# A change to a kernel

A Trainium2 kernel in Tile for eight cores. Each change is traced through the code before it is run; then its result is given, and at the end why.

## The inputs

From the reference program:

~~~python
kernel_name = 'mk_cond_resid_d4_seqx_r2_c4d35f'
~~~

The reference program's inputs, by name, type and shape, before any split over the cores:

~~~text
x: bfloat16 [16, 512, 512]
cond_1024: bfloat16 [16, 512]
L0_cond_W1: bfloat16 [512, 512]
L0_cond_b1: bfloat16 [512]
L0_cond_W2: bfloat16 [512, 512]
L0_cond_b2: bfloat16 [512]
L1_cond_Wx: bfloat16 [512, 512]
L1_cond_Wh: bfloat16 [512, 512]
L1_cond_b: bfloat16 [512]
L2_cond_W_f: bfloat16 [512, 512]
L2_cond_b_f: bfloat16 [512]
L2_cond_W_i: bfloat16 [512, 512]
L2_cond_b_i: bfloat16 [512]
L2_cond_W_h: bfloat16 [512, 512]
L2_cond_b_h: bfloat16 [512]
L3_cond_base_layer: bfloat16 [512, 512]
L3_cond_w1: bfloat16 [512, 512]
L3_cond_b1: bfloat16 [512]
L3_cond_w2: bfloat16 [512, 8192]
L3_cond_b2: bfloat16 [8192]
L3_cond_ln_g: bfloat16 [512]
L3_cond_ln_b: bfloat16 [512]
~~~

## The kernel

This version passes the check below.

~~~python
import contextlib
import numpy as np
import concourse.bass as bass
from concourse import mybir
from concourse.libnrt import (
    PhysicalAddress,
    get_dma_mask_from_physical,
    logical_to_physical_core_id,
)
from concourse.masks import make_identity
AF = mybir.ActivationFunctionType
ALU = mybir.AluOpType
AX = mybir.AxisListType
ET = mybir.EngineType
F32 = mybir.dt.float32
BF16 = mybir.dt.bfloat16
I32 = mybir.dt.int32
GROUPS = [list(range(8))]
S, D = 512, 512
K = 4
CH = 11
NCK = -(-S // CH)
SP_ = NCK * CH
WU = 12
EPS = 1e-8
TOL = 2.0 ** -7
def input_shard_spec():
    allc = ("core_a", "core_b", "hbm")
    return {
        "x": (allc, None, None),
        "L2_cond_W_f": (allc, None),
        "L2_cond_W_i": (allc, None),
        "L2_cond_W_h": (allc, None),
        "L3_cond_w2": (None, allc),
        "L3_cond_b2": (allc,),
    }
def kernel(tc, ins, outs):
    nc = tc.nc
    out = outs[0]
    V, A, G, T = nc.vector, nc.scalar, nc.gpsimd, nc.tensor
    es = contextlib.ExitStack()
    with es:
        es.enter_context(tc.manual_schedule(engines={ET.PE, ET.Activation, ET.DVE, ET.SP, ET.Pool}))
        pid = V.partition_id()
        const = es.enter_context(tc.tile_pool(name="const", bufs=1))
        work = es.enter_context(tc.tile_pool(name="work", bufs=2))
        psum = es.enter_context(tc.tile_pool(name="psum", bufs=4, space=bass.MemoryType.PSUM))
        rps_es = contextlib.ExitStack()
        rpsum = rps_es.enter_context(tc.tile_pool(name="rpsum", bufs=1, space=bass.MemoryType.PSUM))
        fps_es = contextlib.ExitStack()
        fpsum = fps_es.enter_context(tc.tile_pool(name="fpsum", bufs=2, space=bass.MemoryType.PSUM))
        early_es = contextlib.ExitStack()
        early = early_es.enter_context(tc.tile_pool(name="early", bufs=1))
        mine = [[const.tile([128, 512], BF16, name=f"mine{b}{q}") for q in range(K)] for b in range(2)]
        def ps(shape, dt=F32, name="ps"):
            return psum.tile(shape, dt, name=name, tag="ps")
        ident = const.tile([128, 128], BF16, name="ident")
        make_identity(nc, ident[:])
        vnA = ["L0_cond_b1", "L0_cond_b2"]
        vnB = ["L2_cond_b_f", "L2_cond_b_i", "L2_cond_b_h", "L3_cond_b1", "L3_cond_ln_g", "L3_cond_ln_b"]
        vrowA = early.tile([len(vnA) * K, 128], BF16, name="vrowA")
        vrowC = early.tile([K, 128], BF16, name="vrowC")
        vrowB = early.tile([len(vnB) * K, 128], BF16, name="vrowB")
        c16 = early.tile([16, 512], BF16, name="c16")
        A.dma_start(out=c16[:], in_=ins["cond_1024"][:, :])
        for i, (e, n) in enumerate(zip((nc.sync, A), vnA)):
            e.dma_start(out=vrowA[i * K:(i + 1) * K, :], in_=ins[n].rearrange("(k p) -> k p", p=128))
        A.dma_start(out=vrowC[:], in_=ins["L1_cond_b"].rearrange("(k p) -> k p", p=128))
        for i, n in enumerate(vnB):
            G.dma_start(out=vrowB[i * K:(i + 1) * K, :], in_=ins[n].rearrange("(k p) -> k p", p=128))
        def wload(name, pool=None):
            w = (pool or early).tile([128, K, 512], BF16, name="w_" + name)
            nc.sync.dma_start(out=w[:], in_=ins[name].rearrange("(k p) n -> p k n", p=128))
            return w
        W1 = wload("L0_cond_W1")
        W2 = wload("L0_cond_W2")
        xs = [early.tile([128, K, 512], BF16, name=f"xr{b}") for b in range(2)]
        nc.sync.dma_start(out=xs[0][:], in_=ins["x"][0].rearrange("(k p) d -> p k d", p=128))
        Wx = wload("L1_cond_Wx")
        nc.sync.dma_start(out=xs[1][:], in_=ins["x"][1].rearrange("(k p) d -> p k d", p=128))
        Wh = wload("L1_cond_Wh", const)
        wg = early.tile([64, 3, 512], BF16, name="wg")
        for i, n in enumerate(("f", "i", "h")):
            nc.sync.dma_start(out=wg[:, i, :], in_=ins["L2_cond_W_" + n][:, :])
        w1 = wload("L3_cond_w1")
        w2 = early.tile([128, K, 1024], BF16, name="w2")
        nc.sync.dma_start(out=w2[:], in_=ins["L3_cond_w2"].rearrange("(k p) n -> p k n", p=128))
        b2 = early.tile([128, 8], BF16, name="b2")
        nc.sync.dma_start(out=b2[:], in_=ins["L3_cond_b2"].rearrange("(p r) -> p r", r=8))
        base = wload("L3_cond_base_layer", const)
        zer = early.tile([128, 512], BF16, name="zer")
        V.memset(zer[:], 0.0)
        ones_f = const.tile([128, 1], F32, name="ones_f")
        V.memset(ones_f[:], 1.0)
        eps_t = const.tile([128, 2], F32, name="eps_t")
        V.memset(eps_t[:, 0:1], EPS)
        V.memset(eps_t[:, 1:2], EPS * EPS)
        mhalf = early.tile([16, 1], F32, name="mhalf")
        V.memset(mhalf[:], -0.5)
        sink = early.tile([1, 1], F32, name="sink")
        A.activation(sink[:], eps_t[0:1, 0:1], AF.Sigmoid)
        ident2 = const.tile([128, 128], BF16, name="ident2")
        G.tensor_scalar(ident2[:], ident[:], 2.0, None, ALU.mult)
        x1 = [const.tile([128, K, SP_], BF16, name=f"x1_{b}") for b in range(2)]
        xw = [const.tile([128, K, WU + SP_], BF16, name=f"xw{b}") for b in range(2)]
        LCs = [const.tile([128, 513], F32, name=f"LC{m}") for m in range(K)]
        for m in range(K):
            G.memset(LCs[m][:, 0:1], 0.0)
        x2 = [const.tile([128, K, SP_], BF16, name=f"x2_{b}") for b in range(2)]
        hs = [const.tile([128, CH, K, NCK], BF16, name=f"hs{b}") for b in range(2)]
        warm = [early.tile([128, WU, K, NCK], BF16, name=f"warm{b}") for b in range(2)]
        for b in range(2):
            G.memset(x1[b][:, :, S:], 0.0)
            G.memset(xw[b][:, :, 0:WU], 0.0)
            G.memset(xw[b][:, :, WU + S:], 0.0)
            G.memset(warm[b][:, WU - CH - 1, :, 0:1], 0.0)
        rbank = {}
        def open_banks(b, pool):
            for i in range(2):
                t = rbank[b, i] = pool.tile([128, K, NCK], F32, name=f"rb{b}{i}")
                T.matmul(t[:], lhsT=ident[:], rhs=zer[:, :K * NCK].rearrange("p (k n) -> p k n", k=K),
                         start=True, stop=True)
        open_banks(0, rpsum)
        def keep_warm(n, bank=None):
            for _ in range(n):
                if bank is None:
                    T.matmul(rbank[0, 0][:].rearrange("p k n -> p (k n)"), lhsT=ident[:], rhs=zer[:, :K * NCK],
                             start=True, stop=True)
                else:
                    T.matmul(bank[:], lhsT=ident[:], rhs=zer[:], start=True, stop=True)
        keep_warm(6)
        pc = ps([128, K, 16], BF16)
        for k in range(K):
            T.transpose(pc[:, k, :], c16[:, k * 128:(k + 1) * 128], ident[:16, :16])
        c16T = early.tile([128, K, 16], BF16, name="c16T")
        V.tensor_copy(c16T[:], pc[:])
        own = c16T[:, :, bass.ds(pid * 2, 2)].rearrange("p k b -> p b k")
        cT = const.tile([128, 2, K], BF16, name="cT")
        V.tensor_copy(cT[:], own)
        cTf = const.tile([128, 2, K], F32, name="cTf")
        V.tensor_copy(cTf[:], cT[:])
        for b in range(2):
            G.tensor_copy(warm[b][:, WU - 1, :, 0:1], cT[:, b, :].unsqueeze(2))
            G.tensor_copy(warm[b][:, WU - CH - 1, :, 1:2], cT[:, b, :].unsqueeze(2))
        vec = {}
        def vectors(names, row, label):
            n = len(names)
            pv = ps([128, n * K], BF16)
            T.transpose(pv[:], row[:], ident[:n * K, :n * K])
            t = const.tile([128, n, K], F32, name=label)
            V.tensor_copy(t[:].rearrange("p a k -> p (a k)"), pv[:])
            vec.update({x: t[:, i, :] for i, x in enumerate(names)})
        keep_warm(10)
        vectors(vnA, vrowA, "vecA")
        def transpose_w(w, wt):
            for h in range(2):
                p = ps([128, 2, 512], BF16)
                for kk in range(2):
                    for m in range(K):
                        T.transpose(p[:, kk, m * 128:(m + 1) * 128],
                                    w[:, m, (2 * h + kk) * 128:(2 * h + kk + 1) * 128], ident[:])
                V.tensor_copy(wt[:, 2 * h, :], p[:, 0, :])
                A.copy(wt[:, 2 * h + 1, :], p[:, 1, :])
            return wt
        def dense2(wt, rhs, bias, name):
            p = ps([128, K, 2])
            for m in range(K):
                for k in range(K):
                    T.matmul(p[:, m, :], lhsT=wt[:, k, m * 128:(m + 1) * 128], rhs=rhs(k),
                             start=(k == 0), stop=(k == K - 1))
            t = early.tile([128, K, 2], F32, name=name)
            V.tensor_add(t[:], p[:], bias.unsqueeze(2).to_broadcast([128, K, 2]))
            return t
        def x_half(b, h):
            p = fpsum.tile([128, 2, 512], BF16, name="px", tag="px")
            for kk in range(2):
                for q in range(K):
                    T.transpose(p[:, kk, q * 128:(q + 1) * 128],
                                xs[b][:, q, (2 * h + kk) * 128:(2 * h + kk + 1) * 128], ident[:])
            return p
        def x_scale(b, h, p):
            for kk in range(2):
                k = 2 * h + kk
                if h == 0:
                    V.tensor_scalar(x1[b][:, k, :S], p[:, kk, :], g2[:, k, b:b + 1], None, ALU.mult)
                else:
                    A.activation(x1[b][:, k, :S], p[:, kk, :], AF.Copy, scale=g2[:, k, b:b + 1])
        W1T = transpose_w(W1, early.tile([128, K, 512], BF16, name="W1T"))
        keep_warm(6)
        W2T = transpose_w(W2, early.tile([128, K, 512], BF16, name="W2T"))
        zg = dense2(W1T, lambda k: cT[:, :, k], vec["L0_cond_b1"], "zg")
        sg = early.tile([128, K, 2], F32, name="sg")
        A.activation(sg[:], zg[:], AF.Sigmoid)
        h0g = early.tile([128, K, 2], BF16, name="h0g")
        V.tensor_mul(h0g[:], zg[:], sg[:])
        keep_warm(4)
        xp0 = x_half(0, 0)
        zg2 = dense2(W2T, lambda k: h0g[:, k, :], vec["L0_cond_b2"], "zg2")
        xp1 = x_half(0, 1)
        keep_warm(8)
        g2 = early.tile([128, K, 2], F32, name="g2")
        A.activation(g2[:], zg2[:], AF.Sigmoid)
        V.tensor_scalar(g2[:], g2[:], 2.0, None, ALU.add)
        x_scale(0, 0, xp0)
        x_scale(0, 1, xp1)
        st6 = early.tile([16, 6], F32, name="st6")
        V.bn_stats(st6[:], c16[:])
        st2 = early.tile([16, 4], F32, name="st2")
        V.bn_aggr(st2[:, 0:2], st6[:])
        V.tensor_scalar(st2[:, 2:3], st2[:, 1:2], 1e-5, None, ALU.add)
        G.tensor_tensor(st2[:, 3:4], st2[:, 2:3], mhalf[:], ALU.pow)
        cn = early.tile([16, 512], BF16, name="cn")
        def xw_pieces(b, n, eng):
            cnt = 0
            for m in range(K):
                p = ps([128, 512])
                for k in range(K):
                    T.matmul(p[:], lhsT=Wx[:, k, m * 128:(m + 1) * 128], rhs=x1[b][:, k, :S],
                             start=(k == 0), stop=(k == K - 1))
                    cnt += 1
                    if k == K - 1:
                        if eng == "a":
                            A.activation(xw[b][:, m, WU:WU + S], p[:], AF.Identity, bias=vec["L1_cond_b"][:, m:m + 1])
                        else:
                            V.tensor_scalar(xw[b][:, m, WU:WU + S], p[:], vec["L1_cond_b"][:, m:m + 1], None, ALU.add)
                    if cnt % n == 0:
                        yield
        vectors(["L1_cond_b"], vrowC, "vecC")
        g0 = xw_pieces(0, 4, "a")
        next(g0)
        next(g0)
        x_scale(1, 0, x_half(1, 0))
        x_scale(1, 1, x_half(1, 1))
        for _ in g0:
            pass
        vectors(vnB, vrowB, "vecB")
        fps_es.close()
        open_banks(1, rps_es.enter_context(tc.tile_pool(name="rpsum1", bufs=1, space=bass.MemoryType.PSUM)))
        wall = const.tile([128, K, 8, 192], BF16, name="wall")
        wmine = early.tile([128, K, 64, 3], BF16, name="wmine")
        sw = {}
        def side_w():
            p = ps([128, 3, K, 64], BF16)
            for w in range(3):
                for k in range(K):
                    T.transpose(p[:, w, k, :], wg[:, w, k * 128:(k + 1) * 128], ident[:64, :64])
            sw["w"] = p
        def side_w2(w):
            V.tensor_copy(wmine[:, :, :, w], sw["w"][:, w])
        def side_w3():
            inc = ec1.remote_dma_broadcast_einops(wall[:], wmine[:].rearrange("p k o w -> p k (o w)"),
                                                  remote_sem=ec1.sems[0], repeat="R p k f -> S p k R f")
            ec1.wait_inc(ec1.sems[0], inc, acquire=[wall[:]])
        def side_cn():
            V.tensor_scalar(cn[:], c16[:], st2[:, 0:1], st2[:, 3:4], ALU.subtract, ALU.mult)
        def side_ln():
            p = ps([128, K, 16], BF16)
            for k in range(K):
                T.transpose(p[:, k, :], cn[:, k * 128:(k + 1) * 128], ident[:16, :16])
            aeT = early.tile([128, K, 16], BF16, name="aeT")
            aef = early.tile([128, K, 16], F32, name="aef")
            V.tensor_mul(aef[:], p[:], vec["L3_cond_ln_g"].unsqueeze(2).to_broadcast([128, K, 16]))
            V.tensor_add(aeT[:], aef[:], vec["L3_cond_ln_b"].unsqueeze(2).to_broadcast([128, K, 16]))
            sw["aeT"] = aeT
        def side_z():
            p = ps([128, K, 16])
            for m in range(K):
                for k in range(K):
                    T.matmul(p[:, m, :], lhsT=w1[:, k, m * 128:(m + 1) * 128], rhs=sw["aeT"][:, k, :],
                             start=(k == 0), stop=(k == K - 1))
            z = early.tile([128, K, 16], F32, name="z")
            V.tensor_add(z[:], p[:], vec["L3_cond_b1"].unsqueeze(2).to_broadcast([128, K, 16]))
            er = early.tile([128, K, 16], F32, name="er")
            A.activation(er[:], z[:], AF.Erf, scale=float(1.0 / np.sqrt(2.0)))
            zh = early.tile([128, K, 16], F32, name="zh")
            V.tensor_scalar(zh[:], z[:], 0.5, None, ALU.mult)
            sw["er"], sw["zh"] = er, zh
        def side_gelu():
            gl = early.tile([128, K, 16], BF16, name="gl")
            V.scalar_tensor_tensor(gl[:], sw["er"][:], 1.0, sw["zh"][:], ALU.add, ALU.mult)
            sw["gl"] = gl
            sw["pab"] = ps([128, 8, 16])
        def side_ab(r0):
            for r in range(r0, r0 + 2):
                for k in range(K):
                    T.matmul(sw["pab"][:, r, :], lhsT=w2[:, k, r:r + 1017:8], rhs=sw["gl"][:, k, :],
                             start=(k == 0), stop=(k == K - 1))
        ab = early.tile([128, 8, 16], BF16, name="ab")
        def side_exchange():
            ab_mine = early.tile([128, 16, 8], BF16, name="ab_mine")
            V.tensor_add(ab_mine[:].rearrange("p b r -> p r b"), sw["pab"][:],
                         b2[:].unsqueeze(2).to_broadcast([128, 8, 16]))
            inc = ec1.remote_dma_broadcast_einops(
                ab[:], ab_mine[:].rearrange("p (s b) r -> p s (b r)", b=2), remote_sem=ec1.sems[1],
                rearrange="R p S f -> S p R f")
            ec1.wait_inc(ec1.sems[1], inc, acquire=[ab[:]])
        abT = const.tile([8, 2, 2, 512], BF16, name="abT")
        layer = [const.tile([128, K, 512], BF16, name=f"layer{b}") for b in range(2)]
        def side_abT(b):
            p = ps([8, 2, 512], BF16)
            for h in range(2):
                for k in range(K):
                    T.transpose(p[:, h, k * 128:(k + 1) * 128], ab[:, h * K + k, b * 8:(b + 1) * 8], ident[:])
            sw["abT", b] = p
        def side_abT2(b):
            for h in range(2):
                V.tensor_copy(abT[:, b, h], sw["abT", b][:, h])
        def layer_mm(b, k):
            p = pgate[0].tile([128, 512], F32, name="play", tag="play")
            T.matmul(p[:], lhsT=abT[:, b, 0, k * 128:(k + 1) * 128], rhs=abT[:, b, 1, :], start=True, stop=True)
            T.matmul(p[:], lhsT=ident[:], rhs=base[:, k, :], start=False, stop=True, skip_group_check=True)
            T.matmul(p[:, k * 128:(k + 1) * 128], lhsT=ident[:], rhs=ident2[:], start=False, stop=True,
                     skip_group_check=True)
            sw["layer", b, k] = p
        def layer_out(b, k):
            A.copy(layer[b][:, k, :], sw["layer", b, k][:])
        coll_es = contextlib.ExitStack()
        ec1 = coll_es.enter_context(tc.collective(replica_groups=GROUPS, shared_outs=[wall[:], ab[:]], sems=2))
        wcol = wall[:].rearrange("p k r c -> p k (r c)")
        pgate = [None]
        def gate_mm(w, b, m, pool=None):
            p = ps([128, 512]) if pool is None else pool.tile([128, 512], F32, name="pg", tag="pg")
            for k in range(K):
                T.matmul(p[:], lhsT=wcol[:, k, m * 384 + w:m * 384 + w + 382:3], rhs=x2[b][:, k, :S],
                         start=(k == 0), stop=(k == K - 1))
            return p
        def new_state(b):
            return {"b": b, "x3": work.tile([128, K, 512], BF16, name="x3")}
        def l2_g(st, g, m, pool=None):
            st["z", g, m] = gate_mm(g, st["b"], m, pool)
        def l2_sig(st, g, m):
            t = work.tile([128, 512], F32, name="fi"[g], bufs=5)
            A.activation(t[:], st["z", g, m][:], AF.Sigmoid, bias=vec["L2_cond_b_" + "fi"[g]][:, m:m + 1])
            st["fi"[g], m] = t
        def l2_s(st, m):
            s = work.tile([128, 512], F32, name="s", bufs=5)
            G.tensor_add(s[:], st["f", m][:], st["i", m][:])
            st["s", m] = s
        def l2_f2(st, m):
            V.scalar_tensor_tensor(st["f", m][:], st["i", m][:], EPS, st["f", m][:], ALU.mult, ALU.add)
        def l2_n(st, m):
            n_ = work.tile([128, 512], BF16, name="n", bufs=4)
            V.scalar_tensor_tensor(n_[:], st["z", 2, m][:], vec["L2_cond_b_h"][:, m:m + 1], st["i", m][:],
                                   ALU.add, ALU.mult)
            st["n", m] = n_
        def l2_ln(st, m):
            A.activation(st["s", m][:], st["s", m][:], AF.Ln, bias=eps_t[:, 0:1])
            A.activation(st["f", m][:], st["f", m][:], AF.Ln, bias=eps_t[:, 1:2])
        def l2_scan(st, m):
            st["LC", m] = LCs[m]
            V.tensor_tensor_scan(LCs[m][:, 1:513], st["f", m][:], st["s", m][:], 0.0, ALU.add, ALU.subtract)
            G.tensor_add(st["s", m][:], LCs[m][:, 0:512], st["s", m][:])
        def l2_ec(st, m):
            ec = work.tile([128, 512], BF16, name="ec", bufs=4)
            A.activation(ec[:], LCs[m][:, 1:513], AF.Exp)
            G.tensor_mul(ec[:], ec[:], cT[:, st["b"], m:m + 1].to_broadcast([128, 512]))
            st["ec", m] = ec
        def l2_pe(st, m):
            pe = work.tile([128, 512], BF16, name="pe", bufs=3)
            A.activation(pe[:], st["s", m][:], AF.Exp, bias=st["LC", m][:, 512:513], scale=-1.0)
            st["pe", m] = pe
        def l2_q(st, m):
            n_ = st["n", m]
            V.tensor_mul(n_[:], n_[:], st["pe", m][:])
            cum = work.tile([128, 512], BF16, name="cum")
            V.tensor_tensor_scan(cum[:], n_[:], n_[:], 0.0, ALU.add, ALU.bypass)
            st["cum", m] = cum
        def l2_x3(st, m):
            V.tensor_add(st["ec", m][:], st["ec", m][:], x2[st["b"]][:, m, :S])
            V.tensor_add(st["x3"][:, m, :], st["ec", m][:], st["cum", m][:])
        def ln_exp_table():
            A.add_instruction(mybir.InstLoadActFuncSet(name=nc.get_next_instruction_name(), ins=[], outs=[],
                                                       act_func_set_id=6))
        def l2_tail(st, act, n_first):
            ln_exp_table()
            for m in range(K):
                l2_ln(st, m)
                act("ln", m)
            for m in range(K):
                if n_first:
                    l2_n(st, m)
                l2_scan(st, m)
                if not n_first:
                    l2_n(st, m)
                act("scan", m)
            for m in range(K):
                l2_pe(st, m)
                act("pe", m)
                l2_ec(st, m)
                act("ec", m)
                l2_q(st, m)
                if m:
                    l2_x3(st, m - 1)
            l2_x3(st, K - 1)
        def l3_mm(st, q, tag):
            p = pgate[0].tile([128, 512], F32, name="po", tag=tag)
            for k in range(K):
                T.matmul(p[:], lhsT=st["x3"][:, k, q * 128:(q + 1) * 128], rhs=layer[st["b"]][:, k, :],
                         start=(k == 0), stop=(k == K - 1))
            st["o", q] = p
        def l3_out(st, q, eng="a"):
            if eng == "a":
                A.copy(mine[st["b"]][q][:], st["o", q][:])
            else:
                V.tensor_copy(mine[st["b"]][q][:], st["o", q][:])
        NST = WU + CH
        def preload(b, j):
            if j < NST:
                V.tensor_copy(rbank[b, j & 1][:], xw[b][:, :, j:j + CH * (NCK - 1) + 1:CH])
        def x2_slice(b, j):
            e = V if (j >= 3 if b else j in (3, 7, CH - 1)) else G
            tv = slice(j, j + CH * (NCK - 1) + 1, CH)
            e.tensor_add(x2[b][:, :, tv], x1[b][:, :, tv], hs[b][:, j])
        def rnn_step(b, j):
            preload(b, j + 1)
            if j >= WU + 1:
                x2_slice(b, j - WU - 1)
            prev = None if j == 0 else (warm[b][:, j - 1] if j <= WU else hs[b][:, j - WU - 1])
            dst = warm[b][:, j] if j < WU else hs[b][:, j - WU]
            c0 = 2 if j == WU - CH - 1 else (1 if j == WU - 1 else 0)
            p = rbank[b, j & 1]
            if prev is not None:
                for kh, ms in ((0, (0, 1, 2, 3)), (1, (0, 1)), (1, (2, 3))):
                    for m in ms:
                        for k in (2 * kh, 2 * kh + 1):
                            T.matmul(p[:, m, :], lhsT=Wh[:, k, m * 128:(m + 1) * 128], rhs=prev[:, k, :],
                                     start=False, stop=True, skip_group_check=True)
            if prev is None:
                p = xw[b][:, :, 0:CH * (NCK - 1) + 1:CH]
            for mh in range(2):
                A.activation(dst[:, 2 * mh:2 * mh + 2, c0:], p[:, 2 * mh:2 * mh + 2, c0:], AF.Tanh)
            if j == NST - 1:
                x2_slice(b, CH - 1)
        LEAD = 12
        stA = new_state(0)
        g1 = xw_pieces(1, 2, "v")
        sides = {4: side_w, 5: lambda: side_w2(0), 6: lambda: side_w2(1), 7: lambda: (side_w2(2), side_w3()),
                 3: side_cn, 8: side_ln, 10: side_z, 11: side_gelu,
                 LEAD: lambda: side_ab(0), LEAD + 1: lambda: side_ab(2), LEAD + 2: lambda: side_ab(4),
                 LEAD + 3: lambda: side_ab(6), LEAD + 4: side_exchange,
                 NST - 1: lambda: side_abT(0), NST: lambda: (side_abT2(0), side_abT(1)), NST + 1: lambda: side_abT2(1)}
        def gates_a():
            late_sig = None
            for i in range(9):
                if i < 8:
                    g, m = i & 1, i // 2
                    p = ps([128, 512])
                    for k in range(2):
                        T.matmul(p[:], lhsT=wcol[:, k, m * 384 + g:m * 384 + g + 382:3], rhs=x2[0][:, k, :S],
                                 start=(k == 0), stop=False)
                if late_sig:
                    l2_sig(stA, *late_sig)
                    if late_sig[0]:
                        l2_s(stA, late_sig[1])
                if i == 8:
                    break
                yield
                for k in range(2, K):
                    T.matmul(p[:], lhsT=wcol[:, k, m * 384 + g:m * 384 + g + 382:3], rhs=x2[0][:, k, :S],
                             start=False, stop=(k == K - 1))
                stA["z", g, m] = p
                late_sig = (g, m)
                yield
        ga = gates_a()
        for j in range(NST + LEAD):
            if j < NST:
                rnn_step(0, j)
            if j < LEAD:
                next(g1, None)
            else:
                rnn_step(1, j - LEAD)
            if j in sides:
                sides[j]()
            if j > NST:
                next(ga)
            if j in (NST + 8, NST + 11):
                l2_f2(stA, (j - NST - 8) // 3)
        coll_es.close()
        dmax = const.tile([128, 2], F32, name="dmax")
        bad = const.tile([128, 2], F32, name="bad")
        dfs = [early.tile([128, K, NCK - 1], F32, name=f"df{b}") for b in range(2)]
        for b in range(2):
            G.tensor_sub(dfs[b][:], hs[b][:, CH - 1, :, 0:NCK - 1], warm[b][:, WU - 1, :, 1:NCK])
        for _ in ga:
            pass
        l2_f2(stA, 2)
        l2_f2(stA, 3)
        for b in range(2):
            V.tensor_reduce(dmax[:, b:b + 1], dfs[b][:], AX.XY, ALU.max, apply_absolute_value=True)
        V.tensor_scalar(bad[:], dmax[:], TOL, None, ALU.is_le)
        V.tensor_scalar(bad[:], bad[:], -1.0, 1.0, ALU.mult, ALU.add)
        for m in range(K):
            l2_g(stA, 2, m)
        early_es.close()
        rps_es.close()
        late = es.enter_context(tc.tile_pool(name="late", bufs=1, reuse_waits="tile"))
        pgate[0] = es.enter_context(tc.tile_pool(name="psg", bufs=2, space=bass.MemoryType.PSUM, reuse_waits="tile"))
        recvA = [late.tile([128, 7, 2, 512], BF16, name=f"recvA{h}") for h in range(2)]
        recvB = [late.tile([128, 7, 1, 512], BF16, name=f"recvB{q}") for q in range(K)]
        bad_all = late.tile([128, 8, 2], F32, name="bad_all")
        stB = new_state(1)
        pieces = [(b, k) for b in range(2) for k in range(K)]
        for i in range(6):
            l2_g(stB, i & 1, i // 2, pgate[0] if i >= 4 else None)
            layer_mm(*pieces[i])
        for i in (6, 7):
            layer_mm(*pieces[i])
        def layers_out(at, m):
            if at in ("pe", "ec"):
                layer_out(*pieces[2 * m + (at == "ec")])
        keep_warm(6, pgate[0].tile([128, 512], F32, name="idle2", tag="play"))
        l2_tail(stA, layers_out, True)
        for i in range(8):
            if i >= 6:
                l2_g(stB, i & 1, i // 2)
            l2_sig(stB, i & 1, i // 2)
            if i & 1:
                l2_s(stB, i // 2)
                l2_f2(stB, i // 2)
        ov = out[:, :, :].rearrange("(r b) (q p) o -> p r b q o", b=2, p=128)
        with tc.collective(replica_groups=GROUPS,
                           shared_outs=[bad_all[:]] + [t[:] for t in recvA + recvB], sems=7) as cc:
            def gather(b, q0, nq, dest, sem):
                for arm in tc.SwitchCoreId([ET.Pool, ET.SP], n=128):
                    lg = arm.logical
                    r = lg % 8
                    if r == 0:
                        cc.wait_entry_barrier(synchronizes=[dest[:]])
                        for i in range(nq):
                            nc.sync.dma_start(out=ov[:, 0, b, q0 + i], in_=mine[b][q0 + i][:])
                        n = 0
                        for i in range(1, 8):
                            sp = logical_to_physical_core_id(lg - r + i, arm.node_id_4)
                            n += bin(get_dma_mask_from_physical(sp, arm.pa.phys)).count("1")
                        cc.wait_inc(sem, n * nq, acquire=[dest[:]])
                        for i in range(nq):
                            nc.sync.dma_start(out=ov[:, 1:8, b, q0 + i], in_=dest[:, :, i])
                    else:
                        dst = PhysicalAddress.from_phys(
                            logical_to_physical_core_id(lg - r, arm.node_id_4), node_id=arm.pa.node_id)
                        mask = get_dma_mask_from_physical(arm.pa.phys, dst.phys)
                        for i in range(nq):
                            cc.remote_dma(dest[:, r - 1, i], mine[b][q0 + i][:], remote_sem=sem, pid=dst.pnc,
                                          routing_id=dst.rid, dma_engine_mask=mask)
            inc = cc.remote_dma_broadcast_einops(bad_all[:], bad[:], remote_sem=cc.sems[0], repeat="R p c -> S p R c")
            cc.wait_inc(cc.sems[0], inc, acquire=[bad_all[:]])
            for h in range(2):
                for q in (2 * h, 2 * h + 1):
                    l3_mm(stA, q, ("pg", "play")[q & 1])
                for m in (2 * h, 2 * h + 1):
                    l2_g(stB, 2, m)
            def out_a(at, m):
                if at == "ln" and m:
                    l3_out(stA, m - 1)
                if at == "scan" and m == 0:
                    l3_out(stA, K - 1)
                    gather(0, 0, 2, recvA[0], cc.sems[1])
                if at == "scan" and m == 2:
                    gather(0, 2, 2, recvA[1], cc.sems[2])
            l2_tail(stB, out_a, False)
            po = [ps([128, 512]) for q in range(K)]
            for k in range(K):
                for q in range(K):
                    T.matmul(po[q][:], lhsT=stB["x3"][:, k, q * 128:(q + 1) * 128], rhs=layer[1][:, k, :],
                             start=(k == 0), stop=(k == K - 1))
            for q in range(K):
                stB["o", q] = po[q]
                l3_out(stB, q, "av"[q & 1])
            for q in range(K):
                gather(1, q, 1, recvB[q], cc.sems[3 + q])
        pb = ps([1, 16])
        T.matmul(pb[:], lhsT=ones_f[:], rhs=bad_all[:].rearrange("p r c -> p (r c)"), start=True, stop=True)
        bads = const.tile([1, 1], F32, name="bads")
        V.tensor_reduce(bads[:], pb[:], AX.X, ALU.add)
        badi = const.tile([1, 1], I32, name="badi")
        V.tensor_copy(badi[:], bads[:])
        flag = nc.values_load(badi[:], min_val=0, max_val=2048)
        with tc.If(flag > 0, preferred_fallthrough_block=False):
            stt = [work.tile([128, K, NCK], BF16, name=f"st{b}", bufs=1) for b in range(2)]
            with tc.For_i(0, NCK - 1, 1):
                for b in range(2):
                    V.tensor_copy(stt[b][:, :, 0:1], cT[:, b, :].unsqueeze(2))
                    V.tensor_copy(stt[b][:, :, 1:], hs[b][:, CH - 1, :, 0:NCK - 1])
                for j in range(CH):
                    for b in range(2):
                        prev = stt[b][:] if j == 0 else hs[b][:, j - 1]
                        p = ps([128, K, NCK])
                        T.matmul(p[:], lhsT=ident[:],
                                 rhs=xw[b][:, :, WU + j:WU + j + CH * (NCK - 1) + 1:CH], start=True, stop=True)
                        for m in range(K):
                            for k in range(K):
                                T.matmul(p[:, m, :], lhsT=Wh[:, k, m * 128:(m + 1) * 128], rhs=prev[:, k, :],
                                         start=False, stop=True, skip_group_check=True)
                        A.activation(hs[b][:, j], p[:], AF.Tanh)
            for b in range(2):
                st = new_state(b)
                for m in range(K):
                    V.tensor_add(x2[b][:, m, :].rearrange("p (c j) -> p c j", j=CH),
                                 x1[b][:, m, :].rearrange("p (c j) -> p c j", j=CH),
                                 hs[b][:, :, m, :].rearrange("p j c -> p c j"))
                for m in range(K):
                    for g in range(2):
                        l2_g(st, g, m)
                        l2_sig(st, g, m)
                    l2_s(st, m)
                    l2_f2(st, m)
                    l2_g(st, 2, m)
                l2_tail(st, lambda at, m: None, True)
                for q in range(K):
                    l3_mm(st, q, "pg")
                    l3_out(st, q)
            src = nc.dram_tensor("again_src", [2, S, D], BF16)
            dst = nc.dram_tensor("again_dst", [16, S, D], BF16)
            for b in range(2):
                for q in range(K):
                    nc.sync.dma_start(out=src[b, q * 128:(q + 1) * 128, :], in_=mine[b][q][:])
            with tc.collective(replica_groups=GROUPS, shared_outs=[dst[:, :, :]], sems=1) as cc:
                inc = cc.remote_dma_broadcast_einops(dst[:, :, :], src[:, :, :], remote_sem=cc.sems[0],
                                                     repeat="R b s d -> S (R b) s d")
                cc.wait_inc(cc.sems[0], inc, acquire=[dst[:, :, :]])
            for r in range(8):
                nc.sync.dma_start(out=out[2 * r:2 * r + 2], in_=dst[2 * r:2 * r + 2])
~~~

## The check

Each version is built for the chip and then run in the instruction-level simulator with its race detector on. The run must end, and the outputs must be finite and agree with the reference within bounds. A version can fail by a data race, a semaphore race, a deadlock, NaN or inf, wrong values, a read of memory that it has not written, or a refusal by the build. The simulator fills memory that was never written with NaN and refuses most reads of bytes that still belong to an earlier tile. Tile gives a tile its slot at its first write; tiles of one tag take their slots in the order in which the code first writes them, while other ready work may be reordered; a deadlock over slots is found when the kernel is built.

## Change 1, to the kernel above

~~~diff
--- before.py
+++ after.py
@@ -88,6 +88,7 @@
         b2 = early.tile([128, 8], BF16, name="b2")
         nc.sync.dma_start(out=b2[:], in_=ins["L3_cond_b2"].rearrange("(p r) -> p r", r=8))
         base = wload("L3_cond_base_layer", const)
+        baseH = const.tile([128, K, 512], BF16, name="baseH")
         zer = early.tile([128, 512], BF16, name="zer")
         V.memset(zer[:], 0.0)
         ones_f = const.tile([128, 1], F32, name="ones_f")
@@ -285,7 +286,7 @@
                 for k in range(K):
                     T.matmul(sw["pab"][:, r, :], lhsT=w2[:, k, r:r + 1017:8], rhs=sw["gl"][:, k, :],
                              start=(k == 0), stop=(k == K - 1))
-        ab = early.tile([128, 8, 16], BF16, name="ab")
+        ab = const.tile([128, 8, 16], BF16, name="ab")
         def side_exchange():
             ab_mine = early.tile([128, 16, 8], BF16, name="ab_mine")
             V.tensor_add(ab_mine[:].rearrange("p b r -> p r b"), sw["pab"][:],
@@ -294,26 +295,22 @@
                 ab[:], ab_mine[:].rearrange("p (s b) r -> p s (b r)", b=2), remote_sem=ec1.sems[1],
                 rearrange="R p S f -> S p R f")
             ec1.wait_inc(ec1.sems[1], inc, acquire=[ab[:]])
-        abT = const.tile([8, 2, 2, 512], BF16, name="abT")
-        layer = [const.tile([128, K, 512], BF16, name=f"layer{b}") for b in range(2)]
-        def side_abT(b):
+        bT = const.tile([8, 2, 512], BF16, name="bT")
+        aH = const.tile([128, K, 8], BF16, name="aH")
+        def side_bT():
             p = ps([8, 2, 512], BF16)
-            for h in range(2):
+            for b in range(2):
                 for k in range(K):
-                    T.transpose(p[:, h, k * 128:(k + 1) * 128], ab[:, h * K + k, b * 8:(b + 1) * 8], ident[:])
-            sw["abT", b] = p
-        def side_abT2(b):
-            for h in range(2):
-                V.tensor_copy(abT[:, b, h], sw["abT", b][:, h])
-        def layer_mm(b, k):
-            p = pgate[0].tile([128, 512], F32, name="play", tag="play")
-            T.matmul(p[:], lhsT=abT[:, b, 0, k * 128:(k + 1) * 128], rhs=abT[:, b, 1, :], start=True, stop=True)
-            T.matmul(p[:], lhsT=ident[:], rhs=base[:, k, :], start=False, stop=True, skip_group_check=True)
-            T.matmul(p[:, k * 128:(k + 1) * 128], lhsT=ident[:], rhs=ident2[:], start=False, stop=True,
-                     skip_group_check=True)
-            sw["layer", b, k] = p
-        def layer_out(b, k):
-            A.copy(layer[b][:, k, :], sw["layer", b, k][:])
+                    T.transpose(p[:, b, k * 128:(k + 1) * 128], ab[:, K + k, b * 8:(b + 1) * 8], ident[:])
+            sw["bT"] = p
+        def side_bT2():
+            V.tensor_copy(bT[:], sw["bT"][:])
+            V.tensor_mul(aH[:], ab[:, 0:K, 8:16], cT[:, 1, :].unsqueeze(2).to_broadcast([128, K, 8]))
+        def base_mats():
+            for k in range(K):
+                G.tensor_add(base[:, k, k * 128:(k + 1) * 128], base[:, k, k * 128:(k + 1) * 128], ident2[:])
+            for k in range(K):
+                G.tensor_mul(baseH[:, k, :], base[:, k, :], cT[:, 1, k:k + 1].to_broadcast([128, 512]))
         coll_es = contextlib.ExitStack()
         ec1 = coll_es.enter_context(tc.collective(replica_groups=GROUPS, shared_outs=[wall[:], ab[:]], sems=2))
         wcol = wall[:].rearrange("p k r c -> p k (r c)")
@@ -350,10 +347,11 @@
             st["LC", m] = LCs[m]
             V.tensor_tensor_scan(LCs[m][:, 1:513], st["f", m][:], st["s", m][:], 0.0, ALU.add, ALU.subtract)
             G.tensor_add(st["s", m][:], LCs[m][:, 0:512], st["s", m][:])
-        def l2_ec(st, m):
+        def l2_ec(st, m, scaled=True):
             ec = work.tile([128, 512], BF16, name="ec", bufs=4)
             A.activation(ec[:], LCs[m][:, 1:513], AF.Exp)
-            G.tensor_mul(ec[:], ec[:], cT[:, st["b"], m:m + 1].to_broadcast([128, 512]))
+            if scaled:
+                G.tensor_mul(ec[:], ec[:], cT[:, st["b"], m:m + 1].to_broadcast([128, 512]))
             st["ec", m] = ec
         def l2_pe(st, m):
             pe = work.tile([128, 512], BF16, name="pe", bufs=3)
@@ -371,31 +369,43 @@
         def ln_exp_table():
             A.add_instruction(mybir.InstLoadActFuncSet(name=nc.get_next_instruction_name(), ins=[], outs=[],
                                                        act_func_set_id=6))
-        def l2_tail(st, act, n_first):
+        def l2_tail(st, act=lambda at, m: None):
             ln_exp_table()
             for m in range(K):
                 l2_ln(st, m)
                 act("ln", m)
             for m in range(K):
-                if n_first:
+                if ("n", m) not in st:
                     l2_n(st, m)
                 l2_scan(st, m)
-                if not n_first:
-                    l2_n(st, m)
                 act("scan", m)
             for m in range(K):
                 l2_pe(st, m)
-                act("pe", m)
                 l2_ec(st, m)
-                act("ec", m)
                 l2_q(st, m)
                 if m:
                     l2_x3(st, m - 1)
+                act("pe", m)
             l2_x3(st, K - 1)
-        def l3_mm(st, q, tag):
-            p = pgate[0].tile([128, 512], F32, name="po", tag=tag)
+        def rank_mm(pu, lhs, rhs, k, first):
+            T.matmul(pu[:], lhsT=lhs, rhs=rhs, start=first, stop=True, skip_group_check=not first)
+        def l3_u(st, pu):
+            u = work.tile([8, 512], BF16, name="u")
+            A.copy(u[:], pu[:])
+            st["u"] = u
+        def l3_rank(st, q):
+            T.matmul(st["o", q][:], lhsT=st["u"][:, q * 128:(q + 1) * 128], rhs=bT[:, st["b"], :], start=False,
+                     stop=True, skip_group_check=True)
+        def l3_start(st):
+            b = st["b"]
+            pu = pgate[0].tile([8, 512], F32, name="pu", tag="pu")
             for k in range(K):
-                T.matmul(p[:], lhsT=st["x3"][:, k, q * 128:(q + 1) * 128], rhs=layer[st["b"]][:, k, :],
+                rank_mm(pu, ab[:, k, b * 8:(b + 1) * 8], st["x3"][:, k, :], k, k == 0)
+            l3_u(st, pu)
+        def l3_mm(st, q):
+            p = pgate[0].tile([128, 512], F32, name="po", tag="pg")
+            for k in range(K):
+                T.matmul(p[:], lhsT=st["x3"][:, k, q * 128:(q + 1) * 128], rhs=base[:, k, :],
                          start=(k == 0), stop=(k == K - 1))
             st["o", q] = p
         def l3_out(st, q, eng="a"):
@@ -438,7 +448,7 @@
                  3: side_cn, 8: side_ln, 10: side_z, 11: side_gelu,
                  LEAD: lambda: side_ab(0), LEAD + 1: lambda: side_ab(2), LEAD + 2: lambda: side_ab(4),
                  LEAD + 3: lambda: side_ab(6), LEAD + 4: side_exchange,
-                 NST - 1: lambda: side_abT(0), NST: lambda: (side_abT2(0), side_abT(1)), NST + 1: lambda: side_abT2(1)}
+                 9: base_mats, NST - 1: side_bT, NST: side_bT2}
         def gates_a():
             late_sig = None
             for i in range(9):
@@ -499,17 +509,10 @@
         recvB = [late.tile([128, 7, 1, 512], BF16, name=f"recvB{q}") for q in range(K)]
         bad_all = late.tile([128, 8, 2], F32, name="bad_all")
         stB = new_state(1)
-        pieces = [(b, k) for b in range(2) for k in range(K)]
         for i in range(6):
             l2_g(stB, i & 1, i // 2, pgate[0] if i >= 4 else None)
-            layer_mm(*pieces[i])
-        for i in (6, 7):
-            layer_mm(*pieces[i])
-        def layers_out(at, m):
-            if at in ("pe", "ec"):
-                layer_out(*pieces[2 * m + (at == "ec")])
-        keep_warm(6, pgate[0].tile([128, 512], F32, name="idle2", tag="play"))
-        l2_tail(stA, layers_out, True)
+        keep_warm(14, pgate[0].tile([128, 512], F32, name="idle2", tag="pu"))
+        l2_tail(stA)
         for i in range(8):
             if i >= 6:
                 l2_g(stB, i & 1, i // 2)
@@ -517,6 +520,9 @@
             if i & 1:
                 l2_s(stB, i // 2)
                 l2_f2(stB, i // 2)
+                if i >= 5:
+                    l2_g(stB, 2, i // 2 - 2)
+                    l2_n(stB, i // 2 - 2)
         ov = out[:, :, :].rearrange("(r b) (q p) o -> p r b q o", b=2, p=128)
         with tc.collective(replica_groups=GROUPS,
                            shared_outs=[bad_all[:]] + [t[:] for t in recvA + recvB], sems=7) as cc:
@@ -544,27 +550,42 @@
                                           routing_id=dst.rid, dma_engine_mask=mask)
             inc = cc.remote_dma_broadcast_einops(bad_all[:], bad[:], remote_sem=cc.sems[0], repeat="R p c -> S p R c")
             cc.wait_inc(cc.sems[0], inc, acquire=[bad_all[:]])
-            for h in range(2):
-                for q in (2 * h, 2 * h + 1):
-                    l3_mm(stA, q, ("pg", "play")[q & 1])
-                for m in (2 * h, 2 * h + 1):
-                    l2_g(stB, 2, m)
-            def out_a(at, m):
-                if at == "ln" and m:
-                    l3_out(stA, m - 1)
-                if at == "scan" and m == 0:
-                    l3_out(stA, K - 1)
+            l3_start(stA)
+            for q in range(K):
+                l3_mm(stA, q)
+                l3_rank(stA, q)
+                if q < 2:
+                    l2_g(stB, 2, q + 2)
+                    l2_n(stB, q + 2)
+                l3_out(stA, q)
+                if q == 1:
                     gather(0, 0, 2, recvA[0], cc.sems[1])
-                if at == "scan" and m == 2:
-                    gather(0, 2, 2, recvA[1], cc.sems[2])
-            l2_tail(stB, out_a, False)
+            gather(0, 2, 2, recvA[1], cc.sems[2])
+            ln_exp_table()
+            for m in range(K):
+                l2_ln(stB, m)
+                l2_scan(stB, m)
             po = [ps([128, 512]) for q in range(K)]
+            pu = pgate[0].tile([8, 512], F32, name="pu", tag="pu")
+            def part(k, xs_, mat, a_, first):
+                rank_mm(pu, a_, xs_, k, first)
+                for q in range(K):
+                    T.matmul(po[q][:], lhsT=xs_[:, q * 128:(q + 1) * 128], rhs=mat[:, k, :], start=first,
+                             stop=True, skip_group_check=not first)
             for k in range(K):
-                for q in range(K):
-                    T.matmul(po[q][:], lhsT=stB["x3"][:, k, q * 128:(q + 1) * 128], rhs=layer[1][:, k, :],
-                             start=(k == 0), stop=(k == K - 1))
+                part(k, x2[1][:, k, :S], base, ab[:, k, 8:16], k == 0)
+            for m in range(K):
+                l2_ec(stB, m, False)
+                l2_pe(stB, m)
+                l2_q(stB, m)
+                part(m, stB["ec", m][:], baseH, aH[:, m, :], False)
+                if m:
+                    part(m - 1, stB["cum", m - 1][:], base, ab[:, m - 1, 8:16], False)
+            part(K - 1, stB["cum", K - 1][:], base, ab[:, K - 1, 8:16], False)
+            l3_u(stB, pu)
             for q in range(K):
                 stB["o", q] = po[q]
+                l3_rank(stB, q)
                 l3_out(stB, q, "av"[q & 1])
             for q in range(K):
                 gather(1, q, 1, recvB[q], cc.sems[3 + q])
@@ -605,9 +626,11 @@
                     l2_s(st, m)
                     l2_f2(st, m)
                     l2_g(st, 2, m)
-                l2_tail(st, lambda at, m: None, True)
+                l2_tail(st)
+                l3_start(st)
                 for q in range(K):
-                    l3_mm(st, q, "pg")
+                    l3_mm(st, q)
+                    l3_rank(st, q)
                     l3_out(st, q)
             src = nc.dram_tensor("again_src", [2, S, D], BF16)
             dst = nc.dram_tensor("again_dst", [16, S, D], BF16)
~~~

### Trace

Step 1. The diff, hunk by hunk.
- `baseH`: new const tile, 4096 bytes per partition.
- `ab` moves from `early` to `const`, 256 bytes.
- `abT`, `layer`, `side_abT*`, `layer_mm` and `layer_out` go. `bT`, `aH`, `side_bT`, `side_bT2` and `base_mats` arrive.
- `l2_ec` gains `scaled`. `l2_tail` tests `("n", m) not in st`.
- `rank_mm`, `l3_u`, `l3_rank` and `l3_start` are added. `l3_mm` now uses tag "pg" and `base`.
- `sides`: keys 9, 22 and 23 carry the new calls; key 24 disappears.
- `keep_warm(14, ...)` writes a tile of tag "pu".
- Sample 1's third gate moves partly into the sigmoid loop.
- The collective body is rewritten around `part`. The fallback gains `l3_start` and `l3_rank`.

Step 2. Is the algebra equal? Before, layer[k,o] = base + sum_r a[k,r] b[o,r] + 2I. Now `base_mats` adds `ident2` to the diagonal blocks: for k=0 columns 0:128, for k=3 columns 384:512. `u` is `ab[:, k, b*8:(b+1)*8]` transposed times x3, shape [8,512]. `l3_rank` multiplies u[8,128] transposed by `bT[:, b, :]` of [8,512], giving [128,512]. That is x3ᵀ·a·bᵀ, the missing term. The old transposes took h=0 for a (index k) and h=1 for b (index K+k); `ab[:, K + k, ...]` in `side_bT` keeps this.

For sample 1, x3 = ec·c + x2 + cum. `part` sums x2 with `base`, unscaled ec with `baseH` = c·base, and cum with `base`. The u sum uses a, `aH` = c·a, and a. `aH` reads columns 8:16 and `cT[:, 1, :]`, both sample 1. The scale is applied exactly once, because `l2_ec(stB, m, False)` skips the multiply. Terms match.

Step 3. Rounding. The diagonal of `base` becomes about 2 in bf16; the removed `layer` was bf16 with the same 2 included, so that error is of the old size. `baseH`, `aH` and `u` add bf16 roundings, while x3 of sample 1 is no longer rounded. Nothing here exceeds the usual bf16 scale.

Step 4. Who writes the new operands before their first read? `base` is loaded by `wload`; j=9 adds and then multiplies on GpSimd. The Trainium skill's GPSIMD page warns that consecutive Pool instructions are no barrier between cores; here every operand stays on its own partitions, and Tile adds the semaphores. PE first reads `base` in `l3_mm`, long after. `ab` arrives through `side_exchange` at j=16 with `acquire=[ab[:]]`; `side_bT` runs at j=22, `side_bT2` at 23, and the loop ends at 34. `ab` is read again after `coll_es.close()` and `early_es.close()`, but it is now const and no later collective lists it. All bytes of `bT` ([8,2,512]) and `aH` ([128,4,8]) are filled by the two V instructions.

Step 5. Operand legality. `side_bT` puts eight [8,128] bf16 transposes into 2048 bytes, one bank, with even, aligned runs. GpSimd touches only SBUF. Each `pu` row is 512 fp32, one bank. Matmul operands are bf16 in SBUF starting at partition 0. The two SBUF inputs of the `aH` multiply share quadrant 0.

Step 6. Space. Const loses 8192 (`layer`) + 4096 (`abT`) and gains 4096 + 256 + 2048 + 64; `u` adds 2·1024 in `work`. Net shrinkage, so no SBUF refusal. PSUM after `rps_es.close()`: four "ps" banks plus "pg" and "pu" at two each, eight in all.

Step 7. Can "ps" deadlock? After the loop four slots hold z(2,0..3) of stA. PE then writes z(0,0), z(1,0), z(0,1), z(1,1) of stB, each waiting on `l2_n(stA, m)`; those V instructions need only i tiles and z already computed. z(0,2) and z(1,2) go to "pg". In the sigmoid loop the "ps" order is z(2,0) at i=5, z(0,3) at 6, z(1,3) and z(2,1) at 7. Their slots come from the four tiles whose sigmoids were issued at i=0..3. Then z(2,2) follows `l2_n(stB,0)` and z(2,3) follows the sigmoid of z(0,3). The four `po` wait for z(1,3), z(2,1), z(2,2), z(2,3), all consumed earlier. No cycle.

Step 8. Can "pg" or "pu" deadlock? "pg": z(0,2), z(1,2), then po q=0..3. q=0 and 1 follow sigmoids; q=2 follows `l3_out` of q=0, written earlier. "pu": idle2, pu of A, pu of B, which takes the idle slot. PE's `l3_rank(stA, 0)` waits on Act's `l3_u`, which waits only on four matmuls ahead of it.

Step 9. SBUF tags. "n" has four slots: `l2_n(stB,0)` reuses the tile consumed by `l2_q(stA,0)`, earlier on V. "f", "i", "s" have five, with stA's readers before. "cum" has two: `l2_q(stB,2)` needs `part(0, cum)`, issued at m=1; `l2_q(stB,3)` needs `part(1, cum)`, issued at m=2. PE at that point needs only ec[2] and cum[1]. "pe" with three is freed by each `l2_q`. `LCs[m]` is rewritten by stB's scan after stA's exponentials, a dependency Tile orders.

Step 10. Accumulation bits. In `part`, only k=0 of x2 has `start=True`, for pu and each po, each in its own whole bank. By the Trainium skill's PSUM page a first_mm clears its own bank × quadrants, so no group clears another. `l3_mm` opens once and `l3_rank` adds before `l3_out` reads; Act's read and PE's later bank differ or wait.

Step 11. `zer` belongs to closed `early`, and `keep_warm(14, ...)` reads it fourteen times. Could a `late` tile overwrite it? The readings stand before any use of the late tiles in code, which get slots at first write inside the later collective; zer's release depends on all its accessors. The count changes, the position does not.

Step 12. Pool waits. `gather` now precedes all stB scans, so core 0's Pool or SP may wait on other cores' sample 0 data. Those sends never depend on core 0's stB scans or on anything else that core 0 issues behind the gather, so no cross-core cycle. Sources `mine[0][0..1]` are written by `l3_out` before `gather(0,0,2)`, and q=2,3 before the second.

Step 13. Act tables and leftovers. Copies for stA come before `ln_exp_table()`; Ln and Exp follow it. `x3` of stB is created but never written, so it never takes a slot. The fallback calls `l2_tail(st)` with a fresh state, so `l2_n` runs there, ec is scaled, and pu, po and u cycle as in step 8.

Step 14. No fault stands. The riskiest new access is PE reading `ab` after its collective closed; `ab = const.tile(...)` with `acquire=[ab[:]]` closes it. Remaining doubt lies in the never-written `x3` and the slot order. The forecast is a pass.

Verdict before the run: it passes the check (chance of passing: 85 in 100).

### Result

The version passed the check.

## Why change 1 passed

A near version deadlocked:

~~~text
concourse.bass_interp.DeadlockException: Deadlock detected!
Core 0, ins I-1548, BassTilePoolBoundary (release boundary of pool early) from kernel.py::504 deadlocked waiting for instruction I-3868, InstMatmult from kernel.py::391 to complete in instruction I-1548
Core 0, ins I-1548, BassTilePoolBoundary (release boundary of pool early) from kernel.py::504 deadlocked waiting for instruction I-2522, InstMatmult from kernel.py::391 to complete in instruction I-1548
Core 0, ins I-1548, BassTilePoolBoundary (release boundary of pool early) fr
~~~

From that version to this one:

~~~diff
--- before.py
+++ after.py
@@ -287,5 +287,5 @@
                     T.matmul(sw["pab"][:, r, :], lhsT=w2[:, k, r:r + 1017:8], rhs=sw["gl"][:, k, :],
                              start=(k == 0), stop=(k == K - 1))
-        ab = early.tile([128, 8, 16], BF16, name="ab")
+        ab = const.tile([128, 8, 16], BF16, name="ab")
         def side_exchange():
             ab_mine = early.tile([128, 16, 8], BF16, name="ab_mine")
~~~

The easiest place to break was the lifetime of `ab`. Change 1 makes `rank_mm` read it in `l3_start` and `part`, both called after `early_es.close()`, and again in the fallback under `tc.If`. `ab = const.tile([128, 8, 16], BF16, name="ab")` keeps it right: `const` closes only at the end, so the release of `early` need not wait for those readers.

The near version differs in that line alone, with `ab` in `early`. Its message shows I-1548, the release boundary of pool early, waiting for matmuls I-2522 and I-3868, both from one source line. Counted from the hunks of change 1, line 504 is `early_es.close()` and line 391 is the matmul in `rank_mm`, whose only operand from `early` in the near version is `ab`; I-3868 is perhaps in the fallback. The message gives the rule: a pool's release waits for matmuls that the code writes after it. The cycle closes if those matmuls need work behind the release; likely candidates are the `late` tiles and the later blocks, but the message does not print that edge.

A late read of an `early` tile is not fatal by itself: `keep_warm(14, ...)` still reads `zer` after the close and passes. Likely it is spared because it stands before the collective and any write of a `late` tile. The near version stops in this deadlock and gives no outputs.

On a chip. No chip run of this version is shown, and a pass in the simulator leaves that open.

The trace in hindsight. The forecast was right. Step 4 decided it: `ab` "is read again after `coll_es.close()` and `early_es.close()`, but it is now const". Step 14 names the same line, but gives the danger as "reading `ab` after its collective closed"; the near run shows the danger is the release of `early`, and `acquire=[ab[:]]` does not bear on that.

Step 12 is false as to Pool in "core 0's Pool or SP may wait on other cores' sample 0 data": `cc.wait_inc` executes nothing by default, and the readers of `dest` are `nc.sync.dma_start`, so the count holds SP, not Pool.

The sums of step 6 and the slot orders of steps 7 to 9 recount correctly. The result settles step 14's doubts over the unwritten `x3` and the slot order. What step 11 says of the release, that it "depends on all its accessors", is what the near version's message shows for `ab`.

To carry over. When a change adds reads of a tile after its pool's `close()`, check that the tile lives in a pool that outlasts the last reader, later collectives and `tc.If` blocks included.
